# A change to a kernel

A Trainium2 kernel in raw Bass for eight cores. Each change is traced through the code before it is run; then its result is given, and at the end why.

## The inputs

From the reference program:

~~~python
kernel_name = 'mk_recurrent_d2_jaxref_r8_1193d6'
~~~

The reference program's inputs, by name, type and shape, before any split over the cores:

~~~text
L0_attn_x: float32 [2, 1024, 128]
L0_attn_wq: float32 [128, 128]
L0_attn_wk: float32 [128, 128]
L0_attn_wv: float32 [128, 128]
L0_attn_wo: float32 [128, 128]
L0_ffn_w_gate: float32 [352, 128]
L0_ffn_w_up: float32 [352, 128]
L0_ffn_w_down: float32 [128, 352]
L1_attn_w_qkvb: float32 [3088, 128]
L1_attn_w_o: float32 [128, 1024]
L1_attn_ln_g: float32 [128]
L1_attn_ln_b: float32 [128]
L1_ffn_Wr: float32 [128, 4]
L1_ffn_br: float32 [4]
L1_ffn_W1: float32 [4, 128, 512]
L1_ffn_b1: float32 [4, 512]
L1_ffn_W2: float32 [4, 512, 128]
L1_ffn_b2: float32 [4, 128]
~~~

## The kernel

This version passes the check below. Parts that the changes do not touch are left out, as marked.

~~~python
import concourse.bass as bass
from concourse import mybir
from contextlib import ExitStack
CORES = 8
P = 128
SEQS, SEQ, D = 2, 1024, 128
BLOCKS = SEQ // P
HALF = SEQ // 2
HB = BLOCKS // 2
CHUNKS = 4
CHUNK_TILES = [[(i, t) for i in (2 * n, 2 * n + 1) for t in range(SEQS)] for n in range(CHUNKS)]
DVE_TILES = (2, 0, 0, 0)
HEADS, DH = 16, 64
HD = HEADS * DH
FF0 = 352
BLK = 16
EXPERTS, FF1, TOPK = 4, 512, 2
FT = FF1 // P
NF = EXPERTS * FT
SMALL = HEADS + EXPERTS
NB = 3 * HD + SMALL
EPS = 1e-5
SCALE0 = float(D) ** -0.5
SCALE1 = float(DH) ** -0.5
def recurrent_d2_kernel(nc, x, w_attn0, w_gate_up, w_down, rope, w_qkvb, w_o, rows, w1, b1, w2, b2, out):
    fp32 = mybir.dt.float32
    ALU = mybir.AluOpType
    ACT = mybir.ActivationFunctionType
    X_AX = mybir.AxisListType.X
    STEP = 2.0 ** 22 - 4.0
    ctx = ExitStack()
    with ctx:
        def sb(name, shape, dt=fp32):
            return ctx.enter_context(nc.sbuf_tensor(name, shape, dt))
        def pb(name, shape):
            return ctx.enter_context(nc.psum_tensor(name, shape, fp32))
        def sem(name):
            return ctx.enter_context(nc.semaphore(name))
        X = sb("X", [P, BLOCKS, SEQS, D])
        XN_ROPE = sb("XN_ROPE", [P, 4 * SEQ])
        XNT = sb("XNT", [P, SEQS, BLOCKS, P])
        KCS = sb("KCS", [P, 2, SEQS, SEQ])
        PRT = sb("PRT", [P, 2, SEQS, SEQ])
        XN = XN_ROPE[:, 0:2 * SEQ].rearrange("p (i t d) -> p i t d", i=BLOCKS, t=SEQS)
        ROPE = XN_ROPE[:, 2 * SEQ:4 * SEQ].rearrange("p (m s) -> p m s", m=2)
        KC, KS = KCS[:, 0, :, :], KCS[:, 1, :, :]
        PR, PT = PRT[:, 0, :, :], PRT[:, 1, :, :]
        WA = sb("WA", [P, 6, D])
        WVO = sb("WVO", [P, D])
        WGU_ALL = sb("WGU", [P, 2 * 3 * D])
        WGU = WGU_ALL[:, :].rearrange("p (n c k) -> p n c k", n=2, c=3)
        WD = sb("WD", [P, FF0])
        WGUT = sb("WGUT", [P, 2, FF0])
        WDT = sb("WDT", [P, 3, D])
        WB = sb("WB", [P, NB])
        W1 = sb("W1", [P, EXPERTS * FF1])
        WO = sb("WO", [P, HD // P, D])
        ROWS = sb("ROWS", [P, 2 * D + EXPERTS])
        B1 = sb("B1", [P, NF])
# ... lines 60 to 71 left out
        QP = sb("QP", [P, 2, 2, SEQS, P])
        QR = sb("QR", [P, 2, SEQS, P])
        xq = sb("xq", [P, SEQS * D])
        xqT = sb("xqT", [P, SEQS, P])
        def quant_buffers(name, width):
            return [sb(f"{name}_{part}", [P, n]) for part, n in
                    (("amax", width // BLK), ("scale", width // BLK), ("twice", width // BLK), ("inv", width // BLK), ("size", width))]
# ... lines 79 to 87 left out
        AT = sb("AT", [P, SEQS, P])
# ... lines 89 to 96 left out
        ve1 = sb("ve1", [P, SEQS])
        rstd1 = sb("rstd1", [P, SEQS])
        x1n = sb("x1n", [P, SEQS, D])
        x1T = sb("x1T", [P, SEQS, P])
        tb = sb("tb", [P, SEQS, HEADS])
        sig = sb("sig", [P, SEQS, HEADS])
        nlg = sb("nlg", [P, SEQS, EXPERTS])
# ... lines 104 to 111 left out
        EX = XN_ROPE[:, :].rearrange("p (n c) -> p n c", n=4)
        F = KCS[:, :, :, :].rearrange("p m t s -> p (m t) s")
        PD = PRT[:, :, :, :].rearrange("p m t s -> p (m t) s")
# ... lines 115 to 118 left out
        nd = sb("nd", [P, 4, HEADS])
        zz = sb("zz", [P, 3, HEADS])
        rz = sb("rz", [P, 3, HEADS])
        cc = sb("cc", [P, 10, HEADS])
        OX = sb("OX", [P, HD])
        OV = WB[:, 0:2 * HD].rearrange("p (t c) -> p t c", t=SEQS)
        OT = XNT
        hT = sb("hT", [P, 8, SEQS * P])
        mo = sb("mo", [P, 2, SEQS, D])
# ... lines 128 to 136 left out
        R0 = pb("R0", [P, 1024])
        R1 = pb("R1", [P, 1024])
        HH = pb("HH", [P, 1024])
        YY = pb("YY", [P, 1024])
        XT_SLOTS = (R0[:, 0:512], R0[:, 512:1024], R1[:, 0:512], R1[:, 512:1024])
        K_SLOTS = (HH[:, 512:1024], YY[:, 0:512], R0[:, 0:512], R0[:, 512:1024])
        S_SLOTS = (R1, HH)
        HQ_SLOTS = (YY[:, 512:1024], R0[:, 512:1024])
        GU_SLOTS = (YY, R0)
        QK_SLOTS = (R1, R0, HH, R1)
        V_SLOTS = (YY, R0)
        DOWN = (YY[:, 0:D], HH[:, 512:512 + D])
        X1T_SLOTS = (R0[:, 0:P], HH[:, 2 * P:3 * P])
        SM = R0[:, 768:768 + SEQS * SMALL].rearrange("p (t c) -> p t c", t=SEQS)
        H = [HH[:, 0:256], HH[:, 512:768], R1[:, 0:256], R1[:, 512:768]] + [HH[:, f % 2 * 512:f % 2 * 512 + 256] for f in range(4, NF)]
        Y = [R1[:, k * 256:(k + 1) * 256] for k in range(EXPERTS)]
        OT_SLOTS = (HH, YY)
        WO_SLOTS = (R0[:, 0:D], R0[:, 512:512 + D])
        x_in = [sem(f"x_in{n}") for n in range(CHUNKS)]
        wgu_in, wd_in, wa_in = sem("wgu_in"), sem("wd_in"), sem("wa_in")
        rope_in = [sem(f"rope_in{h}") for h in range(2)]
        wb_in, w1_in, b1_in, w2_in = sem("wb_in"), sem("w1_in"), sem("b1_in"), sem("w2_in")
        wo_in, b2_in, rows_in = sem("wo_in"), sem("b2_in"), sem("rows_in")
        ident_zeroed, const_ready = sem("ident_zeroed"), sem("const_ready")
        dve_step = sem("dve_step")
# ... lines 162 to 176 left out
        gu_done, gate_tanh, h_read, hq_ready = sem("gu_done"), sem("gate_tanh"), sem("h_read"), sem("hq_ready")
        hqT_done, hqT_copied, down_done, down_tanh = sem("hqT_done"), sem("hqT_copied"), sem("down_done"), sem("down_tanh")
        x1_ready, var1_ready, rstd1_ready, x1n_ready = sem("x1_ready"), sem("var1_ready"), sem("rstd1_ready"), sem("x1n_ready")
        x1T_done, x1T_ready = sem("x1T_done"), sem("x1T_ready")
        small_done, beta_tanh, logits_read = sem("small_done"), sem("beta_tanh"), sem("logits_read")
        logits_ready, lexp_ready, gates_ready = sem("logits_ready"), sem("lexp_ready"), sem("gates_ready")
        qk_done, qk_relu, qk_exp, feat_ready = sem("qk_done"), sem("qk_relu"), sem("qk_exp"), sem("feat_ready")
        prod_ready = sem("prod_ready")
        v_done = sem("v_done")
        o0_ready, v1_read, o1_ready = sem("o0_ready"), sem("v1_read"), sem("o1_ready")
        oT_done, oT_copied, wo_done = sem("oT_done"), sem("oT_copied"), sem("wo_done")
        mlp1_done, hT_ready, mlp2_done = sem("mlp1_done"), sem("hT_ready"), sem("mlp2_done")
        gwT_done, gwT_copied, bias_done, bias_copied = sem("gwT_done"), sem("gwT_copied"), sem("bias_done"), sem("bias_copied")
# ... lines 190 to 192 left out
        block = ctx.enter_context(nc.Block())
        def by_head(ap):
            return ap.rearrange("p (h d) -> p h d", d=DH)
        def by_seq(ap):
            return ap.rearrange("p (t k) -> p t k", t=SEQS)
        def flat(ap):
            return ap.rearrange("p t d -> p (t d)")
        @block.sync
        def _(sp):
            for n in (0, 2):
                sp.dma_start(X[:, 2 * n:2 * n + 2, :, :], x[:, 2 * n:2 * n + 2, :, :]).then_inc(x_in[n], 16)
            sp.dma_start(WGU_ALL[:, :].rearrange("p (n c k) -> p n c k", n=2, c=3), w_gate_up).then_inc(wgu_in, 16)
            sp.dma_start(ROPE[:, :, 0:HALF], rope[:, :, 0:HALF]).then_inc(rope_in[0], 16)
            sp.dma_start(WD[:, :], w_down).then_inc(wd_in, 16)
            sp.dma_start(WB[:, :], w_qkvb).then_inc(wb_in, 16)
            sp.dma_start(W1[:, :].rearrange("p (e f) -> p e f", e=EXPERTS), w1.rearrange("e d f -> d e f")).then_inc(w1_in, 16)
            sp.dma_start(ROWS[:, :], rows).then_inc(rows_in, 16)
            sp.dma_start(B1[:, :], b1).then_inc(b1_in, 16)
            sp.dma_start(B2[:, :], b2).then_inc(b2_in, 16)
            sp.dma_start(W2[:, :, :], w2.rearrange("e (c p) d -> p (e c) d", p=P)).then_inc(w2_in, 16)
            sp.dma_start(WO[:, :, :], w_o).then_inc(wo_in, 16)
            for t in range(SEQS):
                sp.wait_ge(out_ready, t + 1)
                sp.dma_start(out[:, t, :], OUT[:, t, :]).then_inc(out_sent, 16)
            sp.wait_ge(out_sent, 16 * SEQS)
        @block.gpsimd
        def _(pool):
# ... lines 220 to 229 left out
            def chunk_rstd(n):
                cols = slice(4 * n, 4 * n + 4)
                pool.wait_ge(var_ready, n + 1)
                gp.tensor_tensor(rstd[:, cols], ve[:, cols], minus_half[:, :], ALU.pow).then_inc(rstd_ready, 1)
            for n in range(CHUNKS):
                chunk_rstd(n)
            pool.wait_ge(q_prod, 1)
            gp.tensor_tensor(QR[:, 0, :, :], QP[:, 0, 0, :, :], QP[:, 0, 1, :, :], ALU.add).then_inc(qr_ready, 1)
            pool.wait_ge(q_prod, 3)
            gp.tensor_tensor(QR[:, 1, :, :], QP[:, 1, 0, :, :], QP[:, 1, 1, :, :], ALU.subtract).then_inc(qr_ready, 1)
            for t in range(SEQS):
                pool.wait_ge(var1_ready, t + 1)
                gp.tensor_tensor(rstd1[:, t:t + 1], ve1[:, t:t + 1], minus_half[:, 0:1], ALU.pow).then_inc(rstd1_ready, 1)
            def product(n, f0, f1):
                pool.wait_ge(feat_ready, max(f0, f1) + 1)
                gp.tensor_tensor(PD[:, n, :], F[:, f0, :], F[:, f1, :], ALU.mult).then_inc(prod_ready, 1)
            product(0, 0, 1)
            product(1, 1, 2)
            product(3, 1, 3)
            product(2, 2, 3)
            def rstd_out(t):
                pool.wait_ge(var2_ready, t + 1)
                gp.tensor_tensor(rstd2[:, t:t + 1], ve2[:, t:t + 1], minus_half[:, 0:1], ALU.pow).then_inc(rstd2_ready, 1)
            for t in range(SEQS):
                rstd_out(t)
        @block.scalar
        def _(act):
# ... lines 257 to 263 left out
            def normalise(n):
                act.wait_ge(nmr_ready, n + 1)
                for i, t in CHUNK_TILES[n][DVE_TILES[n]:]:
                    col = 2 * i + t
                    sc.activation(XN[:, i, t, :], X[:, i, t, :], ACT.Identity, bias=nmr[:, col:col + 1],
                                  scale=rstd[:, col:col + 1]).then_inc(xn_act, 1)
            def copy_xnT(n):
                act.wait_ge(xnT_done, n + 1)
                sc.activation(XNT[:, :, 2 * n:2 * n + 2, :], XT_SLOTS[n].rearrange("p (t i k) -> p t i k", t=SEQS, i=2),
                              ACT.Copy).then_inc(xnT_ready, 1)
            def size(q, src, b0, width):
                return sc.activation(q[4][:, b0:b0 + width], src, ACT.Abs, scale=STEP)
            def size_weights():
                act.wait_ge(w_scaled, 1)
                size(q_w, WGU_ALL[:, :], 0, 2 * 3 * D).then_inc(w_sized, 1)
            def size_w_down():
                act.wait_ge(d_scaled, 1)
                size(q_d, WD[:, :], 0, FF0).then_inc(d_sized, 1)
            def size_hidden(t):
                act.wait_ge(h_scaled, t + 1)
                size(q_h, sg[:, t, :], t * FF0, FF0).then_inc(h_sized, 1)
# ... lines 285 to 294 left out
            act.wait_ge(wvo_done, 1)
            sc.activation(WVO[:, :], YY[:, 896:1024], ACT.Copy).then_inc(wvo_ready, 1)
            size_weights()
            act.wait_ge(xqT_done, 1)
            sc.activation(xqT[:, :, :].rearrange("p t k -> p (t k)"), YY[:, 512:768], ACT.Copy).then_inc(xqT_copied, 1)
            def copy_wguT(k, n):
                act.wait_ge(wguT_done, k + 1)
                sc.activation(WGUT[:, n, :], YY[:, n * 512:n * 512 + FF0], ACT.Copy).then_inc(wguT_copied, 1)
            size_w_down()
            copy_wguT(0, 0)
            copy_wguT(1, 1)
            def gate(t):
                act.wait_ge(gu_done, t + 1)
                sc.activation(tg[:, t, :], GU_SLOTS[t][:, 0:FF0], ACT.Tanh, scale=0.5).then_inc(gate_tanh, 1)
            def exp_scores(t, h):
                act.wait_ge(nmax_ready, t + 1)
                sc.activation(PR[:, t, h * HALF:h * HALF + HALF], S_SLOTS[t][:, h * 512:h * 512 + 512], ACT.Exp,
                              bias=nmax[:, t:t + 1], scale=SCALE0, accum_out=rsum[:, t, h:h + 1]).then_inc(p_ready, 1)
            def copy_pT(t):
                act.wait_ge(pT_done, 2 * t + 1)
                sc.activation(PT[:, t, 0:HALF], S_SLOTS[t][:, 0:512], ACT.Copy).then_inc(pT_copied, 1)
            def copy_at(t):
                act.wait_ge(at_done, t + 1)
                sc.activation(AT[:, t, :], S_SLOTS[t][:, 0:P], ACT.Copy).then_inc(at_copied, 1)
            def copy_pT1(t):
                act.wait_ge(pT_done, 2 * t + 2)
                sc.activation(PT[:, t, HALF:SEQ], S_SLOTS[t][:, 512:1024], ACT.Copy).then_inc(pT_copied, 1)
            def copy_hidden(t):
                act.wait_ge(hqT_done, t + 1)
                sc.activation(hqT[:, 0:2, t, :], HQ_SLOTS[t][:, 0:2 * P].rearrange("p (c k) -> p c k", c=2), ACT.Copy).then_inc(hqT_copied, 1)
                sc.activation(hqT[0:96, 2, t, :], HQ_SLOTS[t][0:96, 2 * P:3 * P], ACT.Copy).then_inc(hqT_copied, 1)
            def tanh_down(t):
                act.wait_ge(down_done, t + 1)
                sc.activation(td[:, t, :], DOWN[t], ACT.Tanh, scale=0.5).then_inc(down_tanh, 1)
            def copy_x1T(t):
                act.wait_ge(x1T_done, t + 1)
                sc.activation(x1T[:, t, :], X1T_SLOTS[t], ACT.Copy).then_inc(x1T_ready, 1)
            gate(0)
            exp_scores(0, 0)
            exp_scores(0, 1)
            size_hidden(0)
            gate(1)
            copy_pT(0)
            copy_pT1(0)
            act.wait_ge(wdT_done, 1)
            sc.activation(WDT[:, 0:2, :].rearrange("p c d -> p (c d)"), YY[:, D:3 * D], ACT.Copy).then_inc(wdT_copied, 1)
            sc.activation(WDT[0:96, 2, :], YY[0:96, 3 * D:4 * D], ACT.Copy).then_inc(wdT_copied, 1)
            exp_scores(1, 0)
            exp_scores(1, 1)
# ... lines 344 to 353 left out
            def relu(n):
                act.wait_ge(qk_done, n + 1)
                sc.activation(EX[:, n, :], QK_SLOTS[n][:, :], ACT.Relu, scale=-1.0).then_inc(qk_relu, 1)
            def exp(n):
                act.wait_ge(qk_relu, n + 1)
                sc.activation(EX[:, n, :], EX[:, n, :], ACT.Exp, scale=-1.0).then_inc(qk_exp, 1)
# ... lines 360 to 374 left out
            def copy_oT(t, half):
                act.wait_ge(oT_done, 2 * t + half + 1)
                sc.activation(OT[:, t, 4 * half:4 * half + 4, :].rearrange("p c k -> p (c k)"),
                              OT_SLOTS[t][:, half * 512:half * 512 + 512], ACT.Copy).then_inc(oT_copied, 1)
            for f in range(NF):
                act.wait_ge(mlp1_done, f + 1)
                if f >= 8:
                    act.wait_ge(mlp2_done, f // FT - 1)
                sc.activation(hT[:, f % 8, :], H[f], ACT.Gelu, bias=B1[:, f:f + 1]).then_inc(hT_ready, 1)
            act.wait_ge(gwT_done, 1)
            sc.activation(gwT[:, :, :], by_seq(HH[0:EXPERTS, 0:256]), ACT.Copy).then_inc(gwT_copied, 1)
            act.wait_ge(bias_done, 1)
            sc.activation(mo[:, 1, :, :], by_seq(HH[:, 512:768]), ACT.Copy).then_inc(bias_copied, 1)
            for t in range(SEQS):
                for half in range(2):
                    copy_oT(t, half)
            act.wait_ge(moe_summed, 1)
            sc.activation(tm[:, :, :], mo[:, 1, :, :], ACT.Tanh).then_inc(moe_tanh, 1)
        @block.vector
        def _(dve):
            v = nc.vector
            steps = [0]
            def mark(ins):
                steps[0] += 1
                ins.then_inc(dve_step, 1)
                return steps[0]
            def need(step):
                dve.wait_ge(dve_step, step)
            def link(ins):
                need(mark(ins))
            def blocks(ap):
                return ap.rearrange("p (n k) -> p n k", k=BLK)
            def one_statistic(col):
                return v.bn_stats(st[:, col, :], X[:, col // 2, col % 2, :])
            def statistics(n):
                dve.wait_ge(x_in[n], 16)
                for col in range(4 * n, 4 * n + 4):
                    last = one_statistic(col)
                return mark(last)
            def moments(n, step):
                need(step)
                for col in range(4 * n, 4 * n + 4):
                    last = v.bn_aggr(mv[:, col, :], st[:, col, :])
                link(last)
                v.tensor_scalar(ve[:, 4 * n:4 * n + 4], mv[:, 4 * n:4 * n + 4, 1], EPS, None, ALU.add).then_inc(var_ready, 1)
            def normalise(n):
                dve.wait_ge(rstd_ready, n + 1)
                cols = slice(4 * n, 4 * n + 4)
                v.scalar_tensor_tensor(nmr[:, cols], mv[:, cols, 0], -1.0, rstd[:, cols], ALU.mult, ALU.mult).then_inc(nmr_ready, 1)
                for i, t in CHUNK_TILES[n][:DVE_TILES[n]]:
                    col = 2 * i + t
                    v.tensor_scalar(XN[:, i, t, :], X[:, i, t, :], mv[:, col, 0:1], rstd[:, col:col + 1],
                                    ALU.subtract, ALU.mult).then_inc(xn_dve, 1)
            def block_max(q, src, b):
                return v.tensor_reduce(q[0][:, b], blocks(src), axis=X_AX, op=ALU.max, apply_absolute_value=True)
            def block_scale(q, b):
                return v.tensor_scalar(q[1][:, b], q[0][:, b], 1.0 / 6.0, 1e-12, ALU.mult, ALU.max)
            def block_inverse(q, b):
                return v.reciprocal(q[3][:, b], q[1][:, b])
            def times(q, part, dst, src, b):
                n = b.stop - b.start
                return v.tensor_tensor(blocks(dst), blocks(src), q[part][:, b].unsqueeze(2).broadcast_to([P, n, BLK]), ALU.mult)
            def rounded(q, a, e):
                return v.scalar_tensor_tensor(a, q[4][:, e], 1.5 * STEP, a, ALU.max, ALU.subtract)
# ... lines 439 to 468 left out
            Q = HH[:, 0:512].rearrange("p (m t k) -> p m t k", m=2, t=SEQS)
# ... lines 470 to 477 left out
            def chunk(n):
                return slice(2 * n * P, 2 * n * P + 2 * P)
            def roped(n, table, dst):
                dve.wait_ge(k_done, n + 1)
                dve.wait_ge(rope_in[n // 2], 16)
                return v.tensor_tensor(dst[:, :, chunk(n)], by_seq(K_SLOTS[n]),
                                       ROPE[:, table, chunk(n)].unsqueeze(1).broadcast_to([P, SEQS, 2 * P]), ALU.mult)
            def cosine(n):
                roped(n, 0, KC).then_inc(kc_ready, 1)
            def sine(n):
                roped(n, 1, KS).then_inc(ks_ready, 1)
# ... lines 489 to 526 left out
            def half_max(t, h):
                dve.wait_ge(scores_done, ((1, 3), (2, 4))[t][h])
                return mark(v.tensor_reduce(smax[:, t, h:h + 1], S_SLOTS[t][:, h * 512:h * 512 + 512], axis=X_AX, op=ALU.max))
            def row_max(t, step):
                need(step)
                v.tensor_scalar(nmax[:, t:t + 1], smax[:, t, 0:1], smax[:, t, 1:2], -SCALE0, ALU.max, ALU.mult).then_inc(nmax_ready, 1)
# ... lines 533 to 535 left out
            def silu(t):
                dve.wait_ge(gate_tanh, t + 1)
                return mark(v.scalar_tensor_tensor(sg[:, t, :], tg[:, t, :], 1.0, GU_SLOTS[t][:, 0:FF0], ALU.add, ALU.mult))
            def times_up(t):
                v.tensor_tensor(sg[:, t, :], sg[:, t, :], GU_SLOTS[t][:, 512:512 + FF0], ALU.mult).then_inc(h_read, 1)
            nb = FF0 // BLK
            b, e = [slice(t * nb, t * nb + nb) for t in range(SEQS)], [slice(t * FF0, t * FF0 + FF0) for t in range(SEQS)]
            def half_scales(t):
                ins = v.tensor_scalar(q_h[2][:, b[t]], q_h[0][:, b[t]], 1.0 / 6.0, 2e-12, ALU.mult, ALU.max)
                step = mark(ins)
                v.tensor_scalar(q_h[1][:, b[t]], q_h[0][:, b[t]], 0.5 / 6.0, 1e-12, ALU.mult, ALU.max)
                return step
            def half_inverse(t):
                return v.reciprocal(q_h[3][:, b[t]], q_h[2][:, b[t]])
# ... lines 550 to 584 left out
            def ffn_gated(t):
                dve.wait_ge(down_tanh, t + 1)
                return mark(v.scalar_tensor_tensor(g0[:, t, :], td[:, t, :], 1.0, DOWN[t], ALU.add, ALU.mult))
            def attention_gated(t):
                dve.wait_ge(s_done, t + 1)
                return mark(v.scalar_tensor_tensor(g0[:, t, :], S_SLOTS[t][:, P:2 * P], rinv[:, t:t + 1], g0[:, t, :], ALU.mult, ALU.mult))
            def residual(t):
                v.scalar_tensor_tensor(x1[:, t, :], g0[:, t, :], 0.5, X[:, 0, t, :], ALU.mult, ALU.add).then_inc(x1_ready, 1)
            def variance(t):
                dve.wait_ge(x1_ready, t + 1)
                link(v.bn_stats(st1[:, t, :], x1[:, t, :]))
                link(v.bn_aggr(mv1[:, t, :], st1[:, t, :]))
                v.tensor_scalar(ve1[:, t:t + 1], mv1[:, t, 1:2], EPS, None, ALU.add).then_inc(var1_ready, 1)
            def normalise1(t):
                dve.wait_ge(rstd1_ready, t + 1)
                v.tensor_scalar(x1n[:, t, :], x1[:, t, :], mv1[:, t, 0:1], rstd1[:, t:t + 1], ALU.subtract,
                                ALU.mult).then_inc(x1n_ready, 1)
            k0 = ffn_gated(0)
            need(k0)
            need(kr)
            need(attention_gated(0))
# ... lines 606 to 613 left out
            kr = mark(v.reciprocal(rinv[:, 1:2], rall[:, 1:2]))
            need(k1)
            times(q_h, 1, sg[:, 1, :], sg[:, 1, :], b[1]).then_inc(hq_ready, 1)
            need(ffn_gated(1))
            need(kr)
            need(attention_gated(1))
            residual(1)
            variance(1)
            normalise1(1)
            def features(n):
                dve.wait_ge(qk_exp, n + 1)
                v.scalar_tensor_tensor(F[:, n, :], QK_SLOTS[n][:, :], 0.0, EX[:, n, :], ALU.max, ALU.add).then_inc(feat_ready, 1)
            def sum_features(n):
                dve.wait_ge(feat_ready, n + 1)
                return mark(v.tensor_reduce(fs[:, n, :], by_head(F[:, n, :]), axis=X_AX, op=ALU.add))
            def dot(n, k):
                dve.wait_ge(prod_ready, k)
                return mark(v.tensor_reduce(dots[:, n, :], by_head(PD[:, n, :]), axis=X_AX, op=ALU.add))
            def weigh(dst, values, coef):
                return v.tensor_tensor(by_head(dst), by_head(values),
                                       cc[:, coef, :].unsqueeze(2).broadcast_to([P, HEADS, DH]), ALU.mult)
            features(0)
            s0 = sum_features(0)
            features(1)
            s1 = sum_features(1)
            dve.wait_ge(small_done, 1)
# ... lines 640 to 684 left out
            k3 = mark(v.tensor_tensor(cc[:, 3, :], nd[:, 3, :], rz[:, 1, :], ALU.mult))
            k8 = mark(v.scalar_tensor_tensor(cc[:, 8, :], sig[:, 0, :], SCALE1 / (1 + EPS), rz[:, 2, :], ALU.mult, ALU.mult))
            need(k9)
            k0 = mark(v.tensor_tensor(cc[:, 0, :], cc[:, 9, :], nd[:, 0, :], ALU.mult))
            need(k3)
            k5 = mark(v.tensor_tensor(cc[:, 5, :], cc[:, 4, :], cc[:, 3, :], ALU.mult))
            need(k0)
            dve.wait_ge(v_done, 1)
            weigh(OV[:, 0, :], V_SLOTS[0][:, :], 0).then_inc(o0_ready, 1)
            dve.wait_ge(lexp_ready, 2)
            k = mark(v.scalar_tensor_tensor(wsel[:, :, :], rank[:, :, :], float(TOPK), lexp[:, :, :], ALU.is_lt, ALU.mult))
            need(k5)
# ... lines 697 to 707 left out
            v.scalar_tensor_tensor(gw[:, :, :], wsel[:, :, :], 0.5, wsum[:, :].unsqueeze(2).broadcast_to([P, SEQS, EXPERTS]),
                                   ALU.mult, ALU.mult).then_inc(gates_ready, 1)
            need(k2)
            k = mark(weigh(OX[:, :], V_SLOTS[0][:, :], 2))
            dve.wait_ge(v_done, 2)
            weigh(OV[:, 1, :], V_SLOTS[1][:, :], 1).then_inc(v1_read, 1)
            need(k)
            dve.wait_ge(v1_read, 1)
            for half in range(2):
                cols = slice(half * 512, half * 512 + 512)
                v.tensor_tensor(OV[:, 1, cols], OV[:, 1, cols], OX[:, cols], ALU.add).then_inc(o1_ready, 1)
            def weigh_expert(ex):
                for t in range(SEQS):
                    y = Y[ex][:, t * D:(t + 1) * D]
                    ins = v.scalar_tensor_tensor(mo[:, ex % 2, t, :], y, gw[:, t, ex:ex + 1], mo[:, (ex + 1) % 2, t, :],
                                                 ALU.mult, ALU.add)
                return ins
# ... lines 725 to 732 left out
            def attended(t):
                dve.wait_ge(wo_done, t + 1)
                return mark(v.tensor_tensor(y1[:, t, :], WO_SLOTS[t], x1n[:, t, :], ALU.add))
            def statistic2(t):
                return mark(v.bn_stats(st2[:, t, :], y1[:, t, :]))
            def moments2(t):
                return mark(v.bn_aggr(mv2[:, t, :], st2[:, t, :]))
            def variance2(t):
                v.tensor_scalar(ve2[:, t:t + 1], mv2[:, t, 1:2], EPS, None, ALU.add).then_inc(var2_ready, 1)
            def centred(t):
                return mark(v.scalar_tensor_tensor(yn[:, t, :], y1[:, t, :], mv2[:, t, 0:1], gscale[:, t, :], ALU.subtract, ALU.mult))
            def result(t):
                dve.wait_ge(rstd2_ready, t + 1)
                v.scalar_tensor_tensor(OUT[:, t, :], yn[:, t, :], rstd2[:, t:t + 1], gbias[:, t, :], ALU.mult, ALU.add).then_inc(out_ready, 1)
# ... lines 747 to 771 left out
        def _(pe):
# ... lines 773 to 777 left out
            def transpose_xn(n):
                for tile in range(4):
                    i, t = tile // 2, tile % 2
                    before = sum(DVE_TILES[:n])
                    if tile < DVE_TILES[n]:
                        pe.wait_ge(xn_dve, before + tile + 1)
                    else:
                        pe.wait_ge(xn_act, 4 * n - before + tile - DVE_TILES[n] + 1)
                    last = tr(XT_SLOTS[n][:, (2 * t + i) * P:(2 * t + i + 1) * P], XN[:, 2 * n + i, t, :], ident[:, :])
                last.then_inc(xnT_done, 1)
            def keys(n):
                pe.wait_ge(xnT_ready, n + 1)
                mm(K_SLOTS[n], WA[:, 2, :], XNT[:, :, 2 * n:2 * n + 2, :], start=True, stop=True).then_inc(k_done, 1)
# ... lines 791 to 804 left out
            def transpose_xq():
                pe.wait_ge(wvo_ready, 1)
                pe.wait_ge(xq_ready, 1)
                for t in range(SEQS):
                    last = tr(YY[:, 512 + t * P:512 + (t + 1) * P], xq[:, t * P:(t + 1) * P], ident[:, :])
                last.then_inc(xqT_done, 1)
            def scores(h, t):
                pe.wait_ge(qr_ready, 2)
                pe.wait_ge(kc_ready, 2 * h + 2)
                pe.wait_ge(ks_ready, 2 * h + 2)
                cols = slice(h * HALF, h * HALF + HALF)
                mm(S_SLOTS[t][:, h * 512:h * 512 + 512], QR[:, 0, t, :], KC[:, t, cols], start=True, stop=False)
                mm(S_SLOTS[t][:, h * 512:h * 512 + 512], QR[:, 1, t, :], KS[:, t, cols], start=False, stop=True).then_inc(scores_done, 1)
            def transpose_gate_up(n):
                pe.wait_ge(wgu_quant, 1)
                for c in range(3):
                    w = min(P, FF0 - c * P)
                    last = tr(YY[:, n * 512 + c * P:n * 512 + c * P + w], WGU[0:w, n, c, :], ident[0:w, 0:w])
                last.then_inc(wguT_done, 1)
            def gate_up(t):
                for n in range(2):
                    last = mm(GU_SLOTS[t][:, n * 512:n * 512 + FF0], xqT[:, t, :], WGUT[:, n, :], start=True, stop=True)
                last.then_inc(gu_done, 1)
# ... lines 828 to 838 left out
            def transpose_p(t, h):
                pe.wait_ge(p_ready, 2 * t + h + 1)
                for i in range(HB):
                    last = tr(S_SLOTS[t][:, h * 512 + i * P:h * 512 + (i + 1) * P],
                              PR[:, t, h * HALF + i * P:h * HALF + (i + 1) * P], ident[:, :])
                last.then_inc(pT_done, 1)
            def attend(t):
                for i in range(BLOCKS):
                    if i % HB == 0:
                        pe.wait_ge(pT_copied, 2 * t + i // HB + 1)
                    last = mm(S_SLOTS[t][:, 0:P], XN[:, i, t, :], PT[:, t, i * P:(i + 1) * P], start=i == 0, stop=i == BLOCKS - 1)
                last.then_inc(at_done, 1)
            def attention_out(t):
                pe.wait_ge(at_copied, t + 1)
                mm(S_SLOTS[t][:, P:2 * P], AT[:, t, :], WVO[:, :], start=True, stop=True).then_inc(s_done, 1)
            def transpose_hidden(t):
                pe.wait_ge(hq_ready, t + 1)
                for n in range(3):
                    w = min(P, FF0 - n * P)
                    last = tr(HQ_SLOTS[t][0:w, n * P:(n + 1) * P], sg[:, t, n * P:n * P + w], ident[:, :])
                last.then_inc(hqT_done, 1)
            def down(t):
                pe.wait_ge(hqT_copied, 2 * t + 2)
                for n in range(3):
                    w = min(P, FF0 - n * P)
                    last = mm(DOWN[t], hqT[0:w, n, t, :], WDT[0:w, n, :], start=n == 0, stop=n == 2)
                last.then_inc(down_done, 1)
            def transpose_x1n(t):
                pe.wait_ge(x1n_ready, t + 1)
                tr(X1T_SLOTS[t], x1n[:, t, :], ident[:, :]).then_inc(x1T_done, 1)
            def transpose_w_down():
                pe.wait_ge(wd_quant, 1)
                pe.wait_ge(h_read, 1)
                for c in range(3):
                    w = min(P, FF0 - c * P)
                    last = tr(YY[0:w, (c + 1) * D:(c + 2) * D], WD[:, c * P:c * P + w], ident[:, :])
                last.then_inc(wdT_done, 1)
            def project(t, col, R, m):
                return mm(R[:, m * 512:m * 512 + 512], x1T[:, t, :], WB[:, col + m * 512:col + m * 512 + 512], start=True, stop=True)
            transpose_p(0, 0)
            transpose_p(0, 1)
            transpose_w_down()
# ... lines 881 to 888 left out
            transpose_x1n(0)
            attention_out(1)
            transpose_hidden(1)
            pe.wait_ge(wb_in, 16)
            pe.wait_ge(x1T_ready, 1)
            project(0, 0, QK_SLOTS[0], 0)
            down(1)
            project(0, 0, QK_SLOTS[0], 1).then_inc(qk_done, 1)
            project(0, HD, QK_SLOTS[1], 0)
            project(0, HD, QK_SLOTS[1], 1).then_inc(qk_done, 1)
            def values(t, half):
                return project(t, 2 * HD, V_SLOTS[t], half)
            values(0, 0)
            transpose_x1n(1)
            values(0, 1).then_inc(v_done, 1)
            pe.wait_ge(x1T_ready, 2)
            project(1, 0, QK_SLOTS[2], 0)
            project(1, 0, QK_SLOTS[2], 1).then_inc(qk_done, 1)
            pe.wait_ge(feat_ready, 1)
            project(1, HD, QK_SLOTS[3], 0)
            project(1, HD, QK_SLOTS[3], 1).then_inc(qk_done, 1)
            pe.wait_ge(feat_ready, 2)
            for t in range(SEQS):
                last = mm(SM[:, t, :], x1T[:, t, :], WB[:, 3 * HD:], start=True, stop=True)
            last.then_inc(small_done, 1)
            values(1, 0)
            pe.wait_ge(logits_read, 1)
            values(1, 1).then_inc(v_done, 1)
            def mlp1(f):
                if f < 4:
                    pe.wait_ge(feat_ready, (3, 3, 4, 4)[f])
                else:
                    pe.wait_ge(hT_ready, f - 3 if f < 6 else f - 1)
                mm(H[f], W1[:, f * P:(f + 1) * P], x1T[:, :, :].rearrange("p t k -> p (t k)"),
                   start=True, stop=True).then_inc(mlp1_done, 1)
            def mlp2(ex, quarter):
                t, half = quarter // 2, quarter % 2
                y = Y[ex][:, t * D:(t + 1) * D]
                first = ex * FT + half * FT // 2
                for f in range(first, first + FT // 2):
                    pe.wait_ge(hT_ready, max(f + 1, 4))
                    last = mm(y, hT[:, f % 8, t * P:(t + 1) * P], W2[:, f, :], start=f == ex * FT, stop=f == (ex + 1) * FT - 1)
                if quarter == 3:
                    last.then_inc(mlp2_done, 1)
            def moe(f0, f1):
                for f in range(f0, f1):
                    if f < NF:
                        mlp1(f)
                    if f > FT:
                        mlp2((f - FT - 1) // FT, (f - FT - 1) % FT)
            def transpose_heads(t):
                for n in range(HD // P):
                    if t == 0:
                        pe.wait_ge(o0_ready, 1)
                    else:
                        pe.wait_ge(o1_ready, n // 4 + 1)
                    last = tr(OT_SLOTS[t][:, n * P:(n + 1) * P], OV[:, t, n * P:(n + 1) * P], ident[:, :])
                    if n % 4 == 3:
                        last.then_inc(oT_done, 1)
            def heads_out(t):
                pe.wait_ge(oT_copied, 2 * t + 2)
                for n in range(HD // P):
                    last = mm(WO_SLOTS[t], OT[:, t, n, :], WO[:, n, :], start=n == 0, stop=n == HD // P - 1)
                last.then_inc(wo_done, 1)
            pe.wait_ge(w1_in, 16)
            moe(0, FT + 1)
            pe.wait_ge(w2_in, 16)
            moe(FT + 1, NF)
            pe.wait_ge(gates_ready, 1)
            pe.wait_ge(hT_ready, NF - 1)
            for t in range(SEQS):
                last = tr(HH[0:EXPERTS, t * P:(t + 1) * P], gw[:, t, :], ident[:, :])
            last.then_inc(gwT_done, 1)
            moe(NF, NF + 1)
            pe.wait_ge(gwT_copied, 1)
            pe.wait_ge(b2_in, 16)
            for t in range(SEQS):
                last = mm(HH[:, 512 + t * D:512 + (t + 1) * D], gwT[:, t, :], B2[:, :], start=True, stop=True)
            last.then_inc(bias_done, 1)
            moe(NF + 1, NF + FT + 1)
            pe.wait_ge(bias_copied, 1)
            transpose_heads(0)
            transpose_heads(1)
# ... lines 972 to 975 left out
def kernel(**inputs):
# ... lines 977 to 1001 left out
    for core in range(CORES):
# ... lines 1003 to 1006 left out
    args = [nc.dram_tensor(f"in_{name}", maps[0][f"in_{name}"].shape, mybir.dt.from_np(maps[0][f"in_{name}"].dtype),
                           kind="ExternalInput").ap() for name in order]
    args.append(nc.dram_tensor("out_dram", (P, SEQS, D), mybir.dt.float32, kind="ExternalOutput").ap())
# ... lines 1010 to 1014 left out
~~~

## The check

Each version is built for the chip and then run in the instruction-level simulator with its race detector on. The run must end, and the outputs must be finite and agree with the reference within bounds. A version can fail by a data race, a semaphore race, a deadlock, NaN or inf, wrong values, a read of memory that it has not written, or a refusal by the build. The simulator fills memory that was never written with NaN and refuses most reads of bytes that still belong to an earlier tile.

## Change 1, to the kernel above

~~~diff
--- before.py
+++ after.py
@@ -24,6 +24,7 @@
 SCALE1 = float(DH) ** -0.5
 def recurrent_d2_kernel(nc, x, w_attn0, w_gate_up, w_down, rope, w_qkvb, w_o, rows, w1, b1, w2, b2, out):
     fp32 = mybir.dt.float32
+    f32r = mybir.dt.float32r
     ALU = mybir.AluOpType
     ACT = mybir.ActivationFunctionType
     X_AX = mybir.AxisListType.X
@@ -52,8 +53,12 @@
         WD = sb("WD", [P, FF0])
         WGUT = sb("WGUT", [P, 2, FF0])
         WDT = sb("WDT", [P, 3, D])
-        WB = sb("WB", [P, NB])
-        W1 = sb("W1", [P, EXPERTS * FF1])
+        WB_RAW = sb("WB_RAW", [P, NB])
+        WB = sb("WB", [P, NB], f32r)
+        WB_HIGH = sb("WB_HIGH", [P, NB], f32r)
+        W1_RAW = sb("W1_RAW", [P, EXPERTS * FF1])
+        W1 = sb("W1", [P, EXPERTS * FF1], f32r)
+        W1_HIGH = sb("W1_HIGH", [P, EXPERTS * FF1], f32r)
         WO = sb("WO", [P, HD // P, D])
         ROWS = sb("ROWS", [P, 2 * D + EXPERTS])
         B1 = sb("B1", [P, NF])
@@ -97,7 +102,7 @@
         ve1 = sb("ve1", [P, SEQS])
         rstd1 = sb("rstd1", [P, SEQS])
         x1n = sb("x1n", [P, SEQS, D])
-        x1T = sb("x1T", [P, SEQS, P])
+        x1T = sb("x1T", [P, 3, SEQS, P], f32r)
         tb = sb("tb", [P, SEQS, HEADS])
         sig = sb("sig", [P, SEQS, HEADS])
         nlg = sb("nlg", [P, SEQS, EXPERTS])
@@ -120,8 +125,8 @@
         zz = sb("zz", [P, 3, HEADS])
         rz = sb("rz", [P, 3, HEADS])
         cc = sb("cc", [P, 10, HEADS])
-        OX = sb("OX", [P, HD])
-        OV = WB[:, 0:2 * HD].rearrange("p (t c) -> p t c", t=SEQS)
+        OX, V0 = W1_RAW[:, 0:HD], W1_RAW[:, HD:2 * HD]
+        OV = WB_RAW[:, 0:2 * HD].rearrange("p (t c) -> p t c", t=SEQS)
         OT = XNT
         hT = sb("hT", [P, 8, SEQS * P])
         mo = sb("mo", [P, 2, SEQS, D])
@@ -146,7 +151,7 @@
         QK_SLOTS = (R1, R0, HH, R1)
         V_SLOTS = (YY, R0)
         DOWN = (YY[:, 0:D], HH[:, 512:512 + D])
-        X1T_SLOTS = (R0[:, 0:P], HH[:, 2 * P:3 * P])
+        X1T_SLOTS = (R0[:, 0:P], HH[:, 6 * P:7 * P])
         SM = R0[:, 768:768 + SEQS * SMALL].rearrange("p (t c) -> p t c", t=SEQS)
         H = [HH[:, 0:256], HH[:, 512:768], R1[:, 0:256], R1[:, 512:768]] + [HH[:, f % 2 * 512:f % 2 * 512 + 256] for f in range(4, NF)]
         Y = [R1[:, k * 256:(k + 1) * 256] for k in range(EXPERTS)]
@@ -155,6 +160,8 @@
         x_in = [sem(f"x_in{n}") for n in range(CHUNKS)]
         wgu_in, wd_in, wa_in = sem("wgu_in"), sem("wd_in"), sem("wa_in")
         rope_in = [sem(f"rope_in{h}") for h in range(2)]
+        high_ready = sem("high_ready")
+        low_summed, low_ready = ([sem(f"{name}{n}") for n in range(4)] for name in ("low_summed", "low_ready"))
         wb_in, w1_in, b1_in, w2_in = sem("wb_in"), sem("w1_in"), sem("b1_in"), sem("w2_in")
         wo_in, b2_in, rows_in = sem("wo_in"), sem("b2_in"), sem("rows_in")
         ident_zeroed, const_ready = sem("ident_zeroed"), sem("const_ready")
@@ -177,12 +184,13 @@
         gu_done, gate_tanh, h_read, hq_ready = sem("gu_done"), sem("gate_tanh"), sem("h_read"), sem("hq_ready")
         hqT_done, hqT_copied, down_done, down_tanh = sem("hqT_done"), sem("hqT_copied"), sem("down_done"), sem("down_tanh")
         x1_ready, var1_ready, rstd1_ready, x1n_ready = sem("x1_ready"), sem("var1_ready"), sem("rstd1_ready"), sem("x1n_ready")
-        x1T_done, x1T_ready = sem("x1T_done"), sem("x1T_ready")
+        x1T_done, x1T_high, x1T_low = sem("x1T_done"), sem("x1T_high"), sem("x1T_low")
         small_done, beta_tanh, logits_read = sem("small_done"), sem("beta_tanh"), sem("logits_read")
         logits_ready, lexp_ready, gates_ready = sem("logits_ready"), sem("lexp_ready"), sem("gates_ready")
         qk_done, qk_relu, qk_exp, feat_ready = sem("qk_done"), sem("qk_relu"), sem("qk_exp"), sem("feat_ready")
         prod_ready = sem("prod_ready")
         v_done = sem("v_done")
+        v0_copied, c0_ready = sem("v0_copied"), sem("c0_ready")
         o0_ready, v1_read, o1_ready = sem("o0_ready"), sem("v1_read"), sem("o1_ready")
         oT_done, oT_copied, wo_done = sem("oT_done"), sem("oT_copied"), sem("wo_done")
         mlp1_done, hT_ready, mlp2_done = sem("mlp1_done"), sem("hT_ready"), sem("mlp2_done")
@@ -204,8 +212,8 @@
             sp.dma_start(WGU_ALL[:, :].rearrange("p (n c k) -> p n c k", n=2, c=3), w_gate_up).then_inc(wgu_in, 16)
             sp.dma_start(ROPE[:, :, 0:HALF], rope[:, :, 0:HALF]).then_inc(rope_in[0], 16)
             sp.dma_start(WD[:, :], w_down).then_inc(wd_in, 16)
-            sp.dma_start(WB[:, :], w_qkvb).then_inc(wb_in, 16)
-            sp.dma_start(W1[:, :].rearrange("p (e f) -> p e f", e=EXPERTS), w1.rearrange("e d f -> d e f")).then_inc(w1_in, 16)
+            sp.dma_start(WB_RAW[:, :], w_qkvb).then_inc(wb_in, 16)
+            sp.dma_start(W1_RAW[:, :].rearrange("p (e f) -> p e f", e=EXPERTS), w1.rearrange("e d f -> d e f")).then_inc(w1_in, 16)
             sp.dma_start(ROWS[:, :], rows).then_inc(rows_in, 16)
             sp.dma_start(B1[:, :], b1).then_inc(b1_in, 16)
             sp.dma_start(B2[:, :], b2).then_inc(b2_in, 16)
@@ -237,6 +245,20 @@
             gp.tensor_tensor(QR[:, 0, :, :], QP[:, 0, 0, :, :], QP[:, 0, 1, :, :], ALU.add).then_inc(qr_ready, 1)
             pool.wait_ge(q_prod, 3)
             gp.tensor_tensor(QR[:, 1, :, :], QP[:, 1, 0, :, :], QP[:, 1, 1, :, :], ALU.subtract).then_inc(qr_ready, 1)
+            def add_high(n, RAW, HIGH, c0, c1):
+                pool.wait_ge(high_ready, n + 1)
+                gp.dma_start(out=RAW[:, c0:c1], in_=HIGH[:, c0:c1].bitcast(fp32), accum_op=ALU.add).then_inc(low_summed[n], 16)
+            def low_part(n, W, RAW, c0, c1):
+                pool.wait_ge(low_summed[n], 16)
+                gp.dma_start(out=W[:, c0:c1], in_=RAW[:, c0:c1]).then_inc(low_ready[n], 16)
+            add_high(0, WB_RAW, WB_HIGH, 0, HD)
+            add_high(1, WB_RAW, WB_HIGH, HD, 2 * HD)
+            low_part(0, WB, WB_RAW, 0, HD)
+            add_high(2, WB_RAW, WB_HIGH, 2 * HD, NB)
+            low_part(1, WB, WB_RAW, HD, 2 * HD)
+            add_high(3, W1_RAW, W1_HIGH, 0, EXPERTS * FF1)
+            low_part(2, WB, WB_RAW, 2 * HD, NB)
+            low_part(3, W1, W1_RAW, 0, EXPERTS * FF1)
             for t in range(SEQS):
                 pool.wait_ge(var1_ready, t + 1)
                 gp.tensor_tensor(rstd1[:, t:t + 1], ve1[:, t:t + 1], minus_half[:, 0:1], ALU.pow).then_inc(rstd1_ready, 1)
@@ -247,6 +269,11 @@
             product(1, 1, 2)
             product(3, 1, 3)
             product(2, 2, 3)
+            pool.wait_ge(v0_copied, 2)
+            pool.wait_ge(c0_ready, 1)
+            for half in range(2):
+                gp.tensor_tensor(by_head(OV[:, 0, half * 512:half * 512 + 512]), by_head(V0[:, half * 512:half * 512 + 512]),
+                                 cc[:, 0, half * 8:half * 8 + 8].unsqueeze(2).broadcast_to([P, HEADS // 2, DH]), ALU.mult).then_inc(o0_ready, 1)
             def rstd_out(t):
                 pool.wait_ge(var2_ready, t + 1)
                 gp.tensor_tensor(rstd2[:, t:t + 1], ve2[:, t:t + 1], minus_half[:, 0:1], ALU.pow).then_inc(rstd2_ready, 1)
@@ -300,6 +327,12 @@
             def copy_wguT(k, n):
                 act.wait_ge(wguT_done, k + 1)
                 sc.activation(WGUT[:, n, :], YY[:, n * 512:n * 512 + FF0], ACT.Copy).then_inc(wguT_copied, 1)
+            def high_part(RAW, HIGH, c0, c1):
+                return sc.activation(HIGH[:, c0:c1], RAW[:, c0:c1], ACT.Copy, scale=-1.0)
+            act.wait_ge(wb_in, 16)
+            high_part(WB_RAW, WB_HIGH, 0, HD).then_inc(high_ready, 1)
+            high_part(WB_RAW, WB_HIGH, HD, 2 * HD).then_inc(high_ready, 1)
+            high_part(WB_RAW, WB_HIGH, 2 * HD, NB).then_inc(high_ready, 1)
             size_w_down()
             copy_wguT(0, 0)
             copy_wguT(1, 1)
@@ -328,8 +361,11 @@
                 sc.activation(td[:, t, :], DOWN[t], ACT.Tanh, scale=0.5).then_inc(down_tanh, 1)
             def copy_x1T(t):
                 act.wait_ge(x1T_done, t + 1)
-                sc.activation(x1T[:, t, :], X1T_SLOTS[t], ACT.Copy).then_inc(x1T_ready, 1)
+                sc.activation(x1T[:, 0, t, :], X1T_SLOTS[t], ACT.Copy, scale=-1.0).then_inc(x1T_high, 1)
+                sc.activation(x1T[:, 1, t, :], X1T_SLOTS[t], ACT.Copy).then_inc(x1T_high, 1)
             gate(0)
+            act.wait_ge(w1_in, 16)
+            high_part(W1_RAW, W1_HIGH, 0, EXPERTS * FF1).then_inc(high_ready, 1)
             exp_scores(0, 0)
             exp_scores(0, 1)
             size_hidden(0)
@@ -381,6 +417,10 @@
                 if f >= 8:
                     act.wait_ge(mlp2_done, f // FT - 1)
                 sc.activation(hT[:, f % 8, :], H[f], ACT.Gelu, bias=B1[:, f:f + 1]).then_inc(hT_ready, 1)
+                if f in (6, 7):
+                    act.wait_ge(low_ready[3], 16)
+                    act.wait_ge(v_done, 1)
+                    sc.activation(V0[:, f % 2 * 512:f % 2 * 512 + 512], V_SLOTS[0][:, f % 2 * 512:f % 2 * 512 + 512], ACT.Copy).then_inc(v0_copied, 1)
             act.wait_ge(gwT_done, 1)
             sc.activation(gwT[:, :, :], by_seq(HH[0:EXPERTS, 0:256]), ACT.Copy).then_inc(gwT_copied, 1)
             act.wait_ge(bias_done, 1)
@@ -599,6 +639,9 @@
                 dve.wait_ge(rstd1_ready, t + 1)
                 v.tensor_scalar(x1n[:, t, :], x1[:, t, :], mv1[:, t, 0:1], rstd1[:, t:t + 1], ALU.subtract,
                                 ALU.mult).then_inc(x1n_ready, 1)
+            def low_x1T(t):
+                dve.wait_ge(x1T_high, 2 * t + 2)
+                v.scalar_tensor_tensor(x1T[:, 2, t, :], X1T_SLOTS[t], -1.0, x1T[:, 1, t, :].bitcast(fp32), ALU.mult, ALU.add).then_inc(x1T_low, 1)
             k0 = ffn_gated(0)
             need(k0)
             need(kr)
@@ -614,6 +657,7 @@
             kr = mark(v.reciprocal(rinv[:, 1:2], rall[:, 1:2]))
             need(k1)
             times(q_h, 1, sg[:, 1, :], sg[:, 1, :], b[1]).then_inc(hq_ready, 1)
+            low_x1T(0)
             need(ffn_gated(1))
             need(kr)
             need(attention_gated(1))
@@ -633,6 +677,7 @@
                 return v.tensor_tensor(by_head(dst), by_head(values),
                                        cc[:, coef, :].unsqueeze(2).broadcast_to([P, HEADS, DH]), ALU.mult)
             features(0)
+            low_x1T(1)
             s0 = sum_features(0)
             features(1)
             s1 = sum_features(1)
@@ -685,12 +730,9 @@
             k3 = mark(v.tensor_tensor(cc[:, 3, :], nd[:, 3, :], rz[:, 1, :], ALU.mult))
             k8 = mark(v.scalar_tensor_tensor(cc[:, 8, :], sig[:, 0, :], SCALE1 / (1 + EPS), rz[:, 2, :], ALU.mult, ALU.mult))
             need(k9)
-            k0 = mark(v.tensor_tensor(cc[:, 0, :], cc[:, 9, :], nd[:, 0, :], ALU.mult))
+            v.tensor_tensor(cc[:, 0, :], cc[:, 9, :], nd[:, 0, :], ALU.mult).then_inc(c0_ready, 1)
             need(k3)
             k5 = mark(v.tensor_tensor(cc[:, 5, :], cc[:, 4, :], cc[:, 3, :], ALU.mult))
-            need(k0)
-            dve.wait_ge(v_done, 1)
-            weigh(OV[:, 0, :], V_SLOTS[0][:, :], 0).then_inc(o0_ready, 1)
             dve.wait_ge(lexp_ready, 2)
             k = mark(v.scalar_tensor_tensor(wsel[:, :, :], rank[:, :, :], float(TOPK), lexp[:, :, :], ALU.is_lt, ALU.mult))
             need(k5)
@@ -708,7 +750,8 @@
             v.scalar_tensor_tensor(gw[:, :, :], wsel[:, :, :], 0.5, wsum[:, :].unsqueeze(2).broadcast_to([P, SEQS, EXPERTS]),
                                    ALU.mult, ALU.mult).then_inc(gates_ready, 1)
             need(k2)
-            k = mark(weigh(OX[:, :], V_SLOTS[0][:, :], 2))
+            dve.wait_ge(v0_copied, 2)
+            k = mark(weigh(OX, V_SLOTS[0][:, :], 2))
             dve.wait_ge(v_done, 2)
             weigh(OV[:, 1, :], V_SLOTS[1][:, :], 1).then_inc(v1_read, 1)
             need(k)
@@ -873,8 +916,23 @@
                     w = min(P, FF0 - c * P)
                     last = tr(YY[0:w, (c + 1) * D:(c + 2) * D], WD[:, c * P:c * P + w], ident[:, :])
                 last.then_inc(wdT_done, 1)
-            def project(t, col, R, m):
-                return mm(R[:, m * 512:m * 512 + 512], x1T[:, t, :], WB[:, col + m * 512:col + m * 512 + 512], start=True, stop=True)
+            def project(t, col, R, m, part):
+                W = WB if part == 1 else WB_HIGH
+                return mm(R[:, m * 512:m * 512 + 512], x1T[:, part, t, :], W[:, col + m * 512:col + m * 512 + 512],
+                          start=part == 0, stop=part == 2)
+            def project_both(t, col, R):
+                for part in range(3):
+                    if part == 2:
+                        pe.wait_ge(x1T_low, t + 1)
+                    for m in range(2):
+                        last = project(t, col, R, m, part)
+                return last
+            def project_half(t, col, R, m):
+                for part in range(3):
+                    if part == 2:
+                        pe.wait_ge(x1T_low, t + 1)
+                    last = project(t, col, R, m, part)
+                return last
             transpose_p(0, 0)
             transpose_p(0, 1)
             transpose_w_down()
@@ -889,27 +947,28 @@
             transpose_x1n(0)
             attention_out(1)
             transpose_hidden(1)
-            pe.wait_ge(wb_in, 16)
-            pe.wait_ge(x1T_ready, 1)
-            project(0, 0, QK_SLOTS[0], 0)
+            pe.wait_ge(low_ready[0], 16)
+            pe.wait_ge(x1T_high, 2)
+            project_both(0, 0, QK_SLOTS[0]).then_inc(qk_done, 1)
             down(1)
-            project(0, 0, QK_SLOTS[0], 1).then_inc(qk_done, 1)
-            project(0, HD, QK_SLOTS[1], 0)
-            project(0, HD, QK_SLOTS[1], 1).then_inc(qk_done, 1)
+            pe.wait_ge(low_ready[1], 16)
+            project_both(0, HD, QK_SLOTS[1]).then_inc(qk_done, 1)
             def values(t, half):
-                return project(t, 2 * HD, V_SLOTS[t], half)
+                return project_half(t, 2 * HD, V_SLOTS[t], half)
+            pe.wait_ge(low_ready[2], 16)
             values(0, 0)
             transpose_x1n(1)
             values(0, 1).then_inc(v_done, 1)
-            pe.wait_ge(x1T_ready, 2)
-            project(1, 0, QK_SLOTS[2], 0)
-            project(1, 0, QK_SLOTS[2], 1).then_inc(qk_done, 1)
+            pe.wait_ge(x1T_high, 4)
+            project_half(1, 0, QK_SLOTS[2], 0)
+            project_half(1, 0, QK_SLOTS[2], 1).then_inc(qk_done, 1)
             pe.wait_ge(feat_ready, 1)
-            project(1, HD, QK_SLOTS[3], 0)
-            project(1, HD, QK_SLOTS[3], 1).then_inc(qk_done, 1)
+            project_both(1, HD, QK_SLOTS[3]).then_inc(qk_done, 1)
             pe.wait_ge(feat_ready, 2)
             for t in range(SEQS):
-                last = mm(SM[:, t, :], x1T[:, t, :], WB[:, 3 * HD:], start=True, stop=True)
+                for part in range(3):
+                    W = WB if part == 1 else WB_HIGH
+                    last = mm(SM[:, t, :], x1T[:, part, t, :], W[:, 3 * HD:], start=part == 0, stop=part == 2)
             last.then_inc(small_done, 1)
             values(1, 0)
             pe.wait_ge(logits_read, 1)
@@ -919,8 +978,11 @@
                     pe.wait_ge(feat_ready, (3, 3, 4, 4)[f])
                 else:
                     pe.wait_ge(hT_ready, f - 3 if f < 6 else f - 1)
-                mm(H[f], W1[:, f * P:(f + 1) * P], x1T[:, :, :].rearrange("p t k -> p (t k)"),
-                   start=True, stop=True).then_inc(mlp1_done, 1)
+                for part in range(3):
+                    W = W1 if part == 1 else W1_HIGH
+                    last = mm(H[f], W[:, f * P:(f + 1) * P], x1T[:, part, :, :].rearrange("p t k -> p (t k)"),
+                              start=part == 0, stop=part == 2)
+                last.then_inc(mlp1_done, 1)
             def mlp2(ex, quarter):
                 t, half = quarter // 2, quarter % 2
                 y = Y[ex][:, t * D:(t + 1) * D]
@@ -938,10 +1000,7 @@
                         mlp2((f - FT - 1) // FT, (f - FT - 1) % FT)
             def transpose_heads(t):
                 for n in range(HD // P):
-                    if t == 0:
-                        pe.wait_ge(o0_ready, 1)
-                    else:
-                        pe.wait_ge(o1_ready, n // 4 + 1)
+                    pe.wait_ge((o0_ready, o1_ready)[t], n // 4 + 1)
                     last = tr(OT_SLOTS[t][:, n * P:(n + 1) * P], OV[:, t, n * P:(n + 1) * P], ident[:, :])
                     if n % 4 == 3:
                         last.then_inc(oT_done, 1)
@@ -950,22 +1009,20 @@
                 for n in range(HD // P):
                     last = mm(WO_SLOTS[t], OT[:, t, n, :], WO[:, n, :], start=n == 0, stop=n == HD // P - 1)
                 last.then_inc(wo_done, 1)
-            pe.wait_ge(w1_in, 16)
+            pe.wait_ge(low_ready[3], 16)
             moe(0, FT + 1)
             pe.wait_ge(w2_in, 16)
             moe(FT + 1, NF)
+            moe(NF, NF + FT + 1)
             pe.wait_ge(gates_ready, 1)
-            pe.wait_ge(hT_ready, NF - 1)
             for t in range(SEQS):
                 last = tr(HH[0:EXPERTS, t * P:(t + 1) * P], gw[:, t, :], ident[:, :])
             last.then_inc(gwT_done, 1)
-            moe(NF, NF + 1)
             pe.wait_ge(gwT_copied, 1)
             pe.wait_ge(b2_in, 16)
             for t in range(SEQS):
                 last = mm(HH[:, 512 + t * D:512 + (t + 1) * D], gwT[:, t, :], B2[:, :], start=True, stop=True)
             last.then_inc(bias_done, 1)
-            moe(NF + 1, NF + FT + 1)
             pe.wait_ge(bias_copied, 1)
             transpose_heads(0)
             transpose_heads(1)
~~~

### Trace

1. Hunks in order.
- `f32r` is named. `WB`, `W1` become f32r beside fp32 `WB_RAW`, `W1_RAW` and f32r `WB_HIGH`, `W1_HIGH`. `x1T` becomes `[P, 3, SEQS, P]` f32r.
- `OX`, `V0` move into `W1_RAW`; `OV` moves into `WB_RAW`. `X1T_SLOTS[1]` moves to `HH[:, 768:896]`.
- New semaphores: `high_ready`, `low_summed`, `low_ready`, `x1T_high`, `x1T_low`, `v0_copied`, `c0_ready`. The loads now fill RAW.
- Pool gains four accumulating DMAs, four casting DMAs and the o0 product.
- ACT gains four `high_part` calls, two copies per `copy_x1T`, and the V0 copies at f = 6, 7.
- DVE gains `low_x1T(0)`, `low_x1T(1)`, loses the o0 weigh and waits `v0_copied` before `OX`.
- PE uses three-part projections, SM and MLP1, moves `down(1)`, and moves the rest of `moe` ahead of the gates.

2. Space. WB and W1 add 2·12368 + 2·8192 = 41120 bytes per partition, x1T adds 2048, OX frees 4096: net 39072. The allocations of lines 60 to 71, 79 to 87 and others are left out, so no total can be formed. The space stays a residual risk.

3. Is the arithmetic right in sign? HIGH = −hi(W) (`scale=-1.0`). The accumulate makes RAW = W − hi(W), the low part, and `low_part` puts it in W. `x1T` part 0 is −hi(x), part 1 hi(x), and part 2 is −x + hi(x) = −lo(x). The parts give (−hi x)(−hi W), hi x·lo W and (−lo x)(−hi W): all positive, only lo·lo is dropped. MLP1 and SM choose the same W by part. The values agree closely with the fp32 product.

4. Are the DMAs legal and ordered? The Trainium skill's DMA page ties accumulation and casting, an f32r destination included, to the GpSimd queue; `gp.dma_start` is that queue. `add_high(n)` waits `high_ready >= n + 1`, incremented in ACT order after `wb_in` or `w1_in`, so RAW has landed and been read. `low_part` waits `low_summed[n] >= 16` on a semaphore of its own. The same page warns that an accumulate loses a concurrent write; nothing else writes RAW in that interval, and the four column ranges 0:1024, 1024:2048, 2048:3092 and W1 0:2048 do not overlap.

5. Does PE read unwritten weights? t=0 Q uses columns 0:1024 after `low_ready[0]`, K after `low_ready[1]`, values and the small 20 columns after `low_ready[2]`, MLP1 after `low_ready[3]`. HIGH is ordered through the DMA that reads it. Parts 0 and 1 wait `x1T_high` 2 or 4; part 2 waits `x1T_low` t + 1. SM and MLP1 come after `project_half(1, ...)`, which waited 4 and 2.

6. Can `low_x1T` collide in PSUM? For t=0 DVE reads R0 bank 0 after both ACT copies (`x1T_high >= 2`). PE's `transpose_hidden(1)` writes R0 bank 1. The next printed writer of R0 bank 0 is `project_both(0, HD, R0)`, after `project_both(0, 0, R1)` waited `x1T_low >= 1`. For t=1 DVE reads HH bank 1, while `project_half(1, 0, HH, 0)` writes parts 0 and 1 to HH bank 0. Its part 2 waits `x1T_low >= 2`, so bank 1 is written only after the read. With the former HH[256:384], bank 0 would have been shared; the moved slot closes that.

7. Does the new slot meet `DOWN[1]` at HH[512:640], same bank? `transpose_x1n(1)` waits `x1n_ready >= 2`, reached after `ffn_gated(1)` read DOWN, which itself waited for ACT's tanh. No reader remains.

8. Does moving `down(1)` make a cycle? PE now needs `low_ready[0]` and `x1T_low` 1 first. DVE runs `low_x1T(0)` before `ffn_gated(1)`, right after `hq_ready` 2; it needs only ACT's copies of `transpose_x1n(0)`, issued earlier on PE. Pool's DMAs need `high_ready` 4, which needs `gate(0)`; the preceding Pool work is the rstd and QR ops. ACT's exact place for `copy_x1T` is left out. DVE's `features(0)` before `low_x1T(1)` needs `qk_done` 1, which PE gives before `transpose_x1n(1)`. No cycle shows.

9. Accumulation groups. `project_both` alternates m, that is banks 0 and 1 of a slot, so `start` of one does not clear the other's bits. `project_half` completes one bank's group at a time; `transpose_x1n(1)` lies between complete groups. SM's two t groups share R0 bank 1 but run one after the other on disjoint columns, so clearing bits leaves finished data. R1 at the first projection: bank 0 was last read by `attention_gated(0)`, ahead of x1n 0, and bank 1 by `copy_pT1(0)`, ahead of the second half of `attend(0)`.

10. Reused RAW. ACT writes V0 = W1_RAW[1024:2048] after `low_ready[3] >= 16`, so the last DMA has read it. f = 6 copies columns 0:512, f = 7 copies 512:1024. DVE writes OX after `v0_copied >= 2`, and Pool writes OV[:, 0] after the same wait. OV covers WB_RAW[0:2048], read by `low_part(0)` and `low_part(1)`; ACT's `v_done >= 1` carries PE's waits on `low_ready[0]` to `[2]`. Ordered.

11. The o0 handoff. Pool reads only SBUF: V0 after `v0_copied` 2, `cc[:, 0]` after `c0_ready`. Each half increments `o0_ready`, and PE waits `n // 4 + 1`, that is 1 for n = 0..3 and 2 for 4..7. YY is read by ACT, then by DVE after `v0_copied`; PE writes YY again at `transpose_heads(1)` after `o1_ready` 1, which follows OX. Whether left-out lines 697 to 707 rewrite `cc[:, 0]` is not shown.

12. The reordered tail. `moe(16, 21)` runs mlp2 for (2,3), (3,0) to (3,3), the same sequence as before. Its last trip waits `hT_ready` 16, covering the removed wait on 15 before gwT writes HH bank 0. H[15] in bank 1 was read too, before the bias matmul. ACT's gelu for f = 8..15 waits `mlp2_done` 1 or 2, needing no gates. DVE's gates come before its `v0_copied` wait, and ACT reaches f = 7 without them.

13. `bias_copied` now comes after all MLP2, so a DVE read of Y that uses `mo[:, 1]` falls later than before; the waits in 725 to 732 are left out. `transpose_heads(0)` still waits `bias_copied` before overwriting HH.

14. Operands: STT takes one PSUM tensor and one SBUF tensor; both matmul operands are f32r; f32r data are written as f32r by ACT, DVE and DMA.

15. Forecast: no fault is found. The riskiest new access is `low_x1T(1)` on HH beside PE, closed by the slot in bank 1 and `pe.wait_ge(x1T_low, t + 1)`. The unsummed SBUF total remains; a pass is expected.

Verdict before the run: it passes the check (chance of passing: 77 in 100).

### Result

The version passed the check.

## Why change 1 passed

A near version failed with a data race:

~~~text
RaceCondition: Single-core race (core 0)
WRITE(W1_RAW) without proper synchronization with prior op READ(W1_RAW) that updates low_ready3 to 16, but this WRITE only waited on low_ready3 >= 0. The prior op is SDMA packets on SWDGE queue 0 (qPoolDynamic) engines 0,1,2,3,4,5,6,7,8,9,10,11,12,13,14,15 (#7 on engine 0).
Prior Instruction I-109 :  PL DMACopy wait:S[low_summed3]>=16 out=[dt.float32r@W1_set:[[2048, 128], [1, 2048]]] in=[dt.float32@W1_RAW_set:[[2048, 128], [1, 2048]]] queue=qPoolDynamic mode=Copy oob_is_err=True cce_op=AluOpType.bypass single_packet=False ant_dge_precooked=False  update:S[low_ready3]+=16
[cut]
~~~

From that version to this one (the hunks that bear on the fault; 6 others are left out):

~~~diff
--- before.py
+++ after.py
@@ -126,5 +126,5 @@
         rz = sb("rz", [P, 3, HEADS])
         cc = sb("cc", [P, 10, HEADS])
-        OX = W1_RAW[:, 0:HD]
+        OX, V0 = W1_RAW[:, 0:HD], W1_RAW[:, HD:2 * HD]
         OV = WB_RAW[:, 0:2 * HD].rearrange("p (t c) -> p t c", t=SEQS)
         OT = XNT
@@ -412,4 +418,8 @@
                     act.wait_ge(mlp2_done, f // FT - 1)
                 sc.activation(hT[:, f % 8, :], H[f], ACT.Gelu, bias=B1[:, f:f + 1]).then_inc(hT_ready, 1)
+                if f in (6, 7):
+                    act.wait_ge(low_ready[3], 16)
+                    act.wait_ge(v_done, 1)
+                    sc.activation(V0[:, f % 2 * 512:f % 2 * 512 + 512], V_SLOTS[0][:, f % 2 * 512:f % 2 * 512 + 512], ACT.Copy).then_inc(v0_copied, 1)
             act.wait_ge(gwT_done, 1)
             sc.activation(gwT[:, :, :], by_seq(HH[0:EXPERTS, 0:256]), ACT.Copy).then_inc(gwT_copied, 1)
@@ -744,4 +751,5 @@
                                    ALU.mult, ALU.mult).then_inc(gates_ready, 1)
             need(k2)
+            dve.wait_ge(v0_copied, 2)
             k = mark(weigh(OX, V_SLOTS[0][:, :], 2))
             dve.wait_ge(v_done, 2)
~~~

The easiest place to break was the reuse of `W1_RAW` as scratch (`OX`, `V0`) while `low_part(3, W1, W1_RAW, 0, EXPERTS * FF1)` may still be reading it by DMA. In this version ACT waits `act.wait_ge(low_ready[3], 16)` before each V0 copy, and DVE waits `dve.wait_ge(v0_copied, 2)` directly before `k = mark(weigh(OX, V_SLOTS[0][:, :], 2))`. Both copies follow the full count, so the DVE write to `W1_RAW[:, 0:HD]` is ordered behind the DMA's read.

The near version had `OX = W1_RAW[:, 0:HD]` but no `v0_copied` wait. Its message names a write to `W1_RAW` that "only waited on low_ready3 >= 0", against I-109, the `DMACopy` that reads all 2048 columns. The writer's instruction is cut; it is likely the `OX` weigh, the only compute write to `W1_RAW` printed for that version.

The rule, from the message: a compute write on another engine must be ordered after the read by a wait that carries the DMA's completion. The Trainium skill's DMA page says only the full 16 means that all the data has landed; the copy has by then read its source.

The Pool half is also ordered: `OV` is written after `v0_copied` 2, whose chain includes `v_done` and hence `low_ready[0]` to `[2]`.

The trace in hindsight. The forecast was right. Step 10 decided it: it tied V0 to `low_ready[3]`, and OX to `v0_copied >= 2`, the very order the near version lacked. Step 9's "R1 at the first projection: bank 0 was last read by `attention_gated(0)`" holds: `S_SLOTS[0]` is R1, and columns P:2P, in bank 0, are read there. Steps 2, 8, 11 and 13 leaned on left-out lines: the SBUF sum, the place of `copy_x1T`, `cc[:, 0]` and the Y readers. The result settles those doubts for the build and simulator; the chip is not run.

To carry over. When a loaded buffer becomes scratch while a DMA still reads it as source, check that every new writer, on each engine, has a wait chain reaching that DMA's full completion count.
